# Gram products computed two samples per matmul, with the copies out of PSUM and the column unpacking re-laid for 64-partition halves

A Trainium2 kernel in raw Bass, reviewed for correctness before it was run.

## The reference

~~~python
import numpy as np
import jax
import jax.numpy as jnp
def _softmax(x, axis=-1):
    return jax.nn.softmax(x, axis=axis)
def _gelu(x):
    return jax.nn.gelu(x, approximate=True)
def _silu(x):
    return jax.nn.silu(x)
def _sigmoid(x):
    return jax.nn.sigmoid(x)
def _layernorm(x, axis=-1, eps=1e-05):
    m = jnp.mean(x, axis=axis, keepdims=True)
    v = jnp.var(x, axis=axis, keepdims=True)
    return (x - m) / jnp.sqrt(v + eps)
def _scatter_add(tgt, idx, src, axis=0):
    return tgt.at[idx].add(src)
def _segment_sum(src, seg, n):
    return jax.ops.segment_sum(src, seg, n)
kernel_name = 'mk_dlrm_tower_d1_rec_r8_8e6c21'
def setup_inputs(seed: int=0):
    np.random.seed(seed)
    _w = jnp.asarray
    def _rec_inputs():
        import jax
        import jax.numpy as jnp
        _tk = jax.random.key(seed)
        ids = jnp.stack([jax.random.randint(jax.random.fold_in(_tk, 200 + f), (2048,), 0, v, jnp.int32) for f, v in enumerate([12500, 1250, 12500, 125000, 12500, 12500, 1000, 1250, 1250, 1000, 1250, 12500, 1250, 12500, 12500, 1000, 1000, 1000, 1000, 12500, 1000, 1250, 1000, 1250, 1250, 1000])], axis=1)
        tbl_0 = 0.05 * jax.random.normal(jax.random.fold_in(_tk, 500 + 0), (12500, 128), jnp.float32)
        tbl_1 = 0.05 * jax.random.normal(jax.random.fold_in(_tk, 500 + 1), (1250, 128), jnp.float32)
        tbl_2 = 0.05 * jax.random.normal(jax.random.fold_in(_tk, 500 + 2), (12500, 128), jnp.float32)
        tbl_3 = 0.05 * jax.random.normal(jax.random.fold_in(_tk, 500 + 3), (125000, 128), jnp.float32)
        tbl_4 = 0.05 * jax.random.normal(jax.random.fold_in(_tk, 500 + 4), (12500, 128), jnp.float32)
        tbl_5 = 0.05 * jax.random.normal(jax.random.fold_in(_tk, 500 + 5), (12500, 128), jnp.float32)
        tbl_6 = 0.05 * jax.random.normal(jax.random.fold_in(_tk, 500 + 6), (1000, 128), jnp.float32)
        tbl_7 = 0.05 * jax.random.normal(jax.random.fold_in(_tk, 500 + 7), (1250, 128), jnp.float32)
        tbl_8 = 0.05 * jax.random.normal(jax.random.fold_in(_tk, 500 + 8), (1250, 128), jnp.float32)
        tbl_9 = 0.05 * jax.random.normal(jax.random.fold_in(_tk, 500 + 9), (1000, 128), jnp.float32)
        tbl_10 = 0.05 * jax.random.normal(jax.random.fold_in(_tk, 500 + 10), (1250, 128), jnp.float32)
        tbl_11 = 0.05 * jax.random.normal(jax.random.fold_in(_tk, 500 + 11), (12500, 128), jnp.float32)
        tbl_12 = 0.05 * jax.random.normal(jax.random.fold_in(_tk, 500 + 12), (1250, 128), jnp.float32)
        tbl_13 = 0.05 * jax.random.normal(jax.random.fold_in(_tk, 500 + 13), (12500, 128), jnp.float32)
        tbl_14 = 0.05 * jax.random.normal(jax.random.fold_in(_tk, 500 + 14), (12500, 128), jnp.float32)
        tbl_15 = 0.05 * jax.random.normal(jax.random.fold_in(_tk, 500 + 15), (1000, 128), jnp.float32)
        tbl_16 = 0.05 * jax.random.normal(jax.random.fold_in(_tk, 500 + 16), (1000, 128), jnp.float32)
        tbl_17 = 0.05 * jax.random.normal(jax.random.fold_in(_tk, 500 + 17), (1000, 128), jnp.float32)
        tbl_18 = 0.05 * jax.random.normal(jax.random.fold_in(_tk, 500 + 18), (1000, 128), jnp.float32)
        tbl_19 = 0.05 * jax.random.normal(jax.random.fold_in(_tk, 500 + 19), (12500, 128), jnp.float32)
        tbl_20 = 0.05 * jax.random.normal(jax.random.fold_in(_tk, 500 + 20), (1000, 128), jnp.float32)
        tbl_21 = 0.05 * jax.random.normal(jax.random.fold_in(_tk, 500 + 21), (1250, 128), jnp.float32)
        tbl_22 = 0.05 * jax.random.normal(jax.random.fold_in(_tk, 500 + 22), (1000, 128), jnp.float32)
        tbl_23 = 0.05 * jax.random.normal(jax.random.fold_in(_tk, 500 + 23), (1250, 128), jnp.float32)
        tbl_24 = 0.05 * jax.random.normal(jax.random.fold_in(_tk, 500 + 24), (1250, 128), jnp.float32)
        tbl_25 = 0.05 * jax.random.normal(jax.random.fold_in(_tk, 500 + 25), (1000, 128), jnp.float32)
        _rk = jax.random.fold_in(_tk, 7)
        r_dense_features = -0.000520686 + 1.00062 * jax.random.normal(jax.random.fold_in(_rk, 101), (2048, 128), jnp.float32)
        W_top1 = 0.0405887 * jax.random.normal(jax.random.fold_in(_tk, 801), (607, 512), jnp.float32)
        W_top2 = 0.0441942 * jax.random.normal(jax.random.fold_in(_tk, 802), (512, 256), jnp.float32)
        W_top3 = 0.0625 * jax.random.normal(jax.random.fold_in(_tk, 803), (256, 1), jnp.float32)
        b_top1 = jnp.zeros((512,), jnp.float32)
        b_top2 = jnp.zeros((256,), jnp.float32)
        return (r_dense_features, ids, tbl_0, tbl_1, tbl_2, tbl_3, tbl_4, tbl_5, tbl_6, tbl_7, tbl_8, tbl_9, tbl_10, tbl_11, tbl_12, tbl_13, tbl_14, tbl_15, tbl_16, tbl_17, tbl_18, tbl_19, tbl_20, tbl_21, tbl_22, tbl_23, tbl_24, tbl_25, W_top1, b_top1, W_top2, b_top2, W_top3)
    r_dense_features, ids, tbl_0, tbl_1, tbl_2, tbl_3, tbl_4, tbl_5, tbl_6, tbl_7, tbl_8, tbl_9, tbl_10, tbl_11, tbl_12, tbl_13, tbl_14, tbl_15, tbl_16, tbl_17, tbl_18, tbl_19, tbl_20, tbl_21, tbl_22, tbl_23, tbl_24, tbl_25, W_top1, b_top1, W_top2, b_top2, W_top3 = _rec_inputs()
    def _L0_rec_setup():
        import jax, jax.numpy as jnp
        import numpy as np
        B, F, D = (2048, 26, 128)
        key = jax.random.key(seed)
        k1, k2 = jax.random.split(key)
        dense_features = jax.random.normal(k1, (B, D), dtype=jnp.float32)
        sparse_values = jax.random.normal(k2, (B, F, D), dtype=jnp.float32)
        return {'dense_features': dense_features, 'sparse_values': sparse_values}
    _L0_rec_all = _L0_rec_setup()
    _L0_rec_in = {k: v for k, v in _L0_rec_all.items() if k in ()}
    del _L0_rec_all
    return {'r_dense_features': r_dense_features, 'ids': ids, 'tbl_0': tbl_0, 'tbl_1': tbl_1, 'tbl_2': tbl_2, 'tbl_3': tbl_3, 'tbl_4': tbl_4, 'tbl_5': tbl_5, 'tbl_6': tbl_6, 'tbl_7': tbl_7, 'tbl_8': tbl_8, 'tbl_9': tbl_9, 'tbl_10': tbl_10, 'tbl_11': tbl_11, 'tbl_12': tbl_12, 'tbl_13': tbl_13, 'tbl_14': tbl_14, 'tbl_15': tbl_15, 'tbl_16': tbl_16, 'tbl_17': tbl_17, 'tbl_18': tbl_18, 'tbl_19': tbl_19, 'tbl_20': tbl_20, 'tbl_21': tbl_21, 'tbl_22': tbl_22, 'tbl_23': tbl_23, 'tbl_24': tbl_24, 'tbl_25': tbl_25, 'W_top1': W_top1, 'b_top1': b_top1, 'W_top2': W_top2, 'b_top2': b_top2, 'W_top3': W_top3}
def reference(r_dense_features, ids, tbl_0, tbl_1, tbl_2, tbl_3, tbl_4, tbl_5, tbl_6, tbl_7, tbl_8, tbl_9, tbl_10, tbl_11, tbl_12, tbl_13, tbl_14, tbl_15, tbl_16, tbl_17, tbl_18, tbl_19, tbl_20, tbl_21, tbl_22, tbl_23, tbl_24, tbl_25, W_top1, b_top1, W_top2, b_top2, W_top3):
    import jax
    import jax.numpy as jnp
    def _L0_rec_ref(dense_features, sparse_values):
        import jax, jax.numpy as jnp
        import numpy as np
        B, F, D = (2048, 26, 128)
        sd = jnp.einsum('bfd,bd->bf', sparse_values, dense_features)
        ss = jnp.einsum('bfd,bgd->bfg', sparse_values, sparse_values)
        iu, ju = jnp.triu_indices(F, k=1)
        pairs = ss[:, iu, ju]
        return jnp.concatenate([dense_features, sd, pairs], axis=1)
    e = jnp.stack([tbl_0[ids[:, 0]], tbl_1[ids[:, 1]], tbl_2[ids[:, 2]], tbl_3[ids[:, 3]], tbl_4[ids[:, 4]], tbl_5[ids[:, 5]], tbl_6[ids[:, 6]], tbl_7[ids[:, 7]], tbl_8[ids[:, 8]], tbl_9[ids[:, 9]], tbl_10[ids[:, 10]], tbl_11[ids[:, 11]], tbl_12[ids[:, 12]], tbl_13[ids[:, 13]], tbl_14[ids[:, 14]], tbl_15[ids[:, 15]], tbl_16[ids[:, 16]], tbl_17[ids[:, 17]], tbl_18[ids[:, 18]], tbl_19[ids[:, 19]], tbl_20[ids[:, 20]], tbl_21[ids[:, 21]], tbl_22[ids[:, 22]], tbl_23[ids[:, 23]], tbl_24[ids[:, 24]], tbl_25[ids[:, 25]]], axis=1)
    z = _L0_rec_ref(r_dense_features, e)
    z = z.reshape(z.shape[0], -1)
    h = jnp.concatenate([z, r_dense_features], axis=1)
    h = jnp.maximum(h @ W_top1 + b_top1, 0.0)
    h = jnp.maximum(h @ W_top2 + b_top2, 0.0)
    y = h @ W_top3
    return y
_drawn_inputs = setup_inputs
def setup_inputs(seed=0):
    import zlib
    import numpy as np
    out = dict(_drawn_inputs(seed))
    spreads = {'b_top1': (0.0, 0.1), 'b_top2': (0.0, 0.1)}
    factors = {}
    for name, (base, spread) in spreads.items():
        noise = np.random.default_rng([zlib.crc32(name.encode()), seed]).standard_normal(out[name].shape)
        drawn = base * np.exp(spread * noise) if base else spread * noise
        out[name] = jnp.asarray(drawn.astype(out[name].dtype))
    for name, factor in factors.items():
        out[name] = (out[name] * factor).astype(out[name].dtype)
    return out
~~~

## The kernel before

This version passed the check below.

~~~python
from contextlib import ExitStack
import concourse.bass as bass
from concourse import mybir
F32 = mybir.dt.float32
F32R = mybir.dt.float32r
I32 = mybir.dt.int32
ALU = mybir.AluOpType
ACT = mybir.ActivationFunctionType
P = 128
LOOKED_UP = (6, 9, 15, 16, 17, 18, 20)
GATHERED = tuple(f for f in range(26) if f not in LOOKED_UP)
FEATURES = 1 + len(GATHERED) + len(LOOKED_UP)
ROWS = 1 + len(GATHERED)
LOOKUPS = len(LOOKED_UP)
PAIRS = FEATURES * (FEATURES - 1) // 2
LATER = FEATURES - 1
BANK = 512
TILES = 4
CHUNK = TILES * P
GROUP = 4
GROUPS = P // GROUP
TALL = GROUP * FEATURES
WIDE = GROUP * LATER
QUAD = 32
ACROSS = (GROUP - 1) * QUAD + QUAD - 4
TURN = BANK // P
TURNS = -(-ROWS // TURN)
UNIT_BANKS = 2
PER_BANK = BANK // WIDE
UNIT = UNIT_BANKS * PER_BANK
UNITS = GROUPS // UNIT
COLS_TURNS = -(-LATER // TURN)
K_PAIRS = 3
PK = PAIRS // K_PAIRS
K1 = 1 + K_PAIRS
K_ROWS = 8
HOTS = LOOKUPS * K_ROWS
H1_SLOTS = 2
HOT_SLOTS = 4
ID_SLOTS = 2
BLOCKS = {
    ("unit", 2, 0): 4, ("unit", 2, 1): 4, ("unit", 2, 2): 4, ("unit", 2, 3): 4,
    ("unit", 3, 0): 4, ("unit", 3, 1): 4, ("unit", 3, 2): 4, ("unit", 3, 3): 4,
    ("columns", 6): 4, ("pairs", 2): 4,
    ("layer1", 0): 4, ("layer1", 1): 4, ("layer1", 2): 4, ("layer1", 3): 4,
}
FIRST_HOTS = ("unit", 1, 2)
LATE = 4
assert sum(BLOCKS.values()) == HOTS and sum(n for step, n in BLOCKS.items() if step[0] == "unit") == LATE * K_ROWS
STEPS = ([("unit", t, u) for t in range(TILES) for u in range(UNITS)] + [("columns", g) for g in range(COLS_TURNS)]
         + [("pairs", k) for k in range(K_PAIRS)] + [("layer1", n) for n in range(4)])
LAYER2_AFTER = ((), (0,), (), (1, 2))
DMA = 16
def offset(row):
    return row * FEATURES - row * (row + 1) // 2
def turn_range(g):
    return g * TURN, min((g + 1) * TURN, ROWS)
def turns_before(u, awaited):
    if awaited and u >= UNITS - 1:
        return range(TURNS - 1, TURNS - 1 + (u == UNITS))
    return range(-(-u * TURNS // UNITS), min(-(-(u + 1) * TURNS // UNITS), TURNS))
def blocks_before(step):
    return sum(BLOCKS.get(before, 0) for before in STEPS[:STEPS.index(step)])
def blocks_after(*step):
    return range(blocks_before(step), blocks_before(step) + BLOCKS.get(step, 0))
def hots_after(*step):
    ahead = [min(n + HOT_SLOTS, HOTS) for n in (blocks_before(step), blocks_before(step) + BLOCKS.get(step, 0))]
    if STEPS.index(step) <= STEPS.index(FIRST_HOTS):
        return range(ahead[1] if step == FIRST_HOTS else 0)
    return range(ahead[0], ahead[1])
def dlrm_tower(nc, dense, ids, ids_t, tables, w1, b1, w2, b2, w3, out):
    B, D = dense.shape
    H1, H2 = w1.shape[1], w2.shape[1]
    N1, N2 = H1 // P, H2 // P
    chunks = B // CHUNK
    RK = tables[LOOKED_UP[0]].shape[0] // K_ROWS
    assert D == P and PK * K_PAIRS == PAIRS and B % CHUNK == 0
    assert all(tables[f].shape[0] == RK * K_ROWS for f in LOOKED_UP) and K_ROWS % HOT_SLOTS == 0
    first_pair, dense_again = D, D + PAIRS
    ALL_TURNS, ALL_UNITS = TILES * TURNS, TILES * UNITS
    COLS_STEPS = (-(-COLS_TURNS // 2), COLS_TURNS // 2)
    with ExitStack() as ctx:
        def sb(name, shape, dt=F32):
            return ctx.enter_context(nc.sbuf_tensor(name, shape, dt))
        def sem(name):
            return ctx.enter_context(nc.semaphore(name))
        ident = sb("ident", [P, P])
        w1_hi = sb("w1_hi", [P, K1, H1], F32R)
        w1_lo = sb("w1_lo", [P, K1, H1], F32R)
        w2_hi = sb("w2_hi", [P, N1, H2], F32R)
        w2_lo = sb("w2_lo", [P, N1, H2], F32R)
        w3_sb = sb("w3_sb", [P, N2])
        b1_sb = sb("b1_sb", [P, N1])
        b2_sb = sb("b2_sb", [P, N2])
        table_hi = sb("table_hi", [RK, LOOKUPS, K_ROWS, D], F32R)
        table_lo = sb("table_lo", [RK, LOOKUPS, K_ROWS, D], F32R)
        row_number = sb("row_number", [RK, K_ROWS])
        row_number_int = sb("row_number_int", [RK, K_ROWS], I32)
        index = sb("index", [P, TILES, 26], I32)
        rows = sb("rows", [P, TILES, ROWS, D])
        turned = sb("turned", [P, 2, GROUPS, TALL])
        table_ids = sb("table_ids", [RK, ID_SLOTS, CHUNK], I32)
        one_hot = sb("one_hot", [RK, HOT_SLOTS, CHUNK], F32R)
        looked_up = sb("looked_up", [P, LOOKUPS, CHUNK])
        input_hi = sb("input_hi", [P, K1, CHUNK], F32R)
        input_lo = sb("input_lo", [P, K1, CHUNK], F32R)
        gram = sb("gram", [P, TILES * GROUPS, LATER])
        h1_hi = sb("h1_hi", [P, H1_SLOTS, CHUNK], F32R)
        h1_lo = sb("h1_lo", [P, H1_SLOTS, CHUNK], F32R)
        h2 = sb("h2", [P, N2, CHUNK])
        pairs = turned[:, (TILES - 1) % 2].rearrange("p i f -> p (i f)")[:, 0:GROUP * PAIRS].rearrange("p (q f) -> p q f", q=GROUP)
        h1_whole = gram[:].rearrange("p a f -> p (a f)")[:, 0:N1 * CHUNK].rearrange("p (n b) -> p n b", n=N1)
        y = h2[0:1, 0, :]
        raw = [room[0:RK, n * K_ROWS * D:(n + 1) * K_ROWS * D]
               for room in (turned[:].rearrange("p a i f -> p (a i f)"), h2[:].rearrange("p n b -> p (n b)"))
               for n in range(room.shape[1] // (K_ROWS * D))][0:LOOKUPS]
        w1_raw = gram[:].rearrange("p a f -> p (a f)")[:, 0:(K1 + 1) * H1].rearrange("p (k n) -> p k n", k=K1 + 1)
        w2_raw = looked_up[:, LOOKUPS - 2:LOOKUPS].rearrange("p s b -> p (s b)")
        assert N1 * H2 == 2 * CHUNK
        turn_bank = [ctx.enter_context(nc.psum_tensor(f"turn_bank{i}", [P, TURN, P], F32)) for i in range(2)]
        gram_bank = [ctx.enter_context(nc.psum_tensor(f"gram_bank{i}", [P, UNIT_BANKS, BANK], F32)) for i in range(2)]
        late_bank = [ctx.enter_context(nc.psum_tensor(f"late_bank{i}", [P, BANK], F32)) for i in range(2)]
        ident_made = sem("ident_made")
        numbers_made = sem("numbers_made")
        numbers_ready = sem("numbers_ready")
        weights_loaded = sem("weights_loaded")
        table_loaded = [sem(f"table_loaded{s}") for s in range(LOOKUPS)]
        hi_made = sem("hi_made")
        lo_made = sem("lo_made")
        w1_merged = sem("w1_merged")
        w1_hi_made = sem("w1_hi_made")
        w1_lo_made = sem("w1_lo_made")
        w2_hi_made = sem("w2_hi_made")
        w2_lo_made = sem("w2_lo_made")
        index_loaded = [sem(f"index_loaded{t}") for t in range(TILES)]
        dense_loaded = [sem(f"dense_loaded{t}") for t in range(TILES)]
        ids_loaded = [sem(f"ids_loaded{s}") for s in range(LOOKUPS)]
        gathers_begun = sem("gathers_begun")
        gathered = [[sem(f"gathered{t}_{g}") for g in range(TURNS)] for t in range(TILES)]
        one_hot_made = sem("one_hot_made")
        one_hot_used = sem("one_hot_used")
        found_copied = sem("found_copied")
        found_placed = sem("found_placed")
        rows_turned = sem("rows_turned")
        rows_copied = sem("rows_copied")
        gram_done = sem("gram_done")
        gaps_cleared = sem("gaps_cleared")
        gram_copied = [sem(f"gram_copied{i}") for i in range(2)]
        cols_turned = sem("cols_turned")
        cols_copied = [sem(f"cols_copied{i}") for i in range(2)]
        pairs_turned = sem("pairs_turned")
        pairs_hi_made = sem("pairs_hi_made")
        pairs_split = sem("pairs_split")
        dense_hi_made = sem("dense_hi_made")
        dense_split = sem("dense_split")
        h1_summed = sem("h1_summed")
        h1_made = sem("h1_made")
        h1_hi_made = sem("h1_hi_made")
        h1_split = sem("h1_split")
        h1_used = sem("h1_used")
        h2_summed = sem("h2_summed")
        h2_made = sem("h2_made")
        y_summed = sem("y_summed")
        y_copied = sem("y_copied")
        stored = sem("stored")
        w1_rows = w1[first_pair:first_pair + PAIRS, :].rearrange("(k p) n -> p k n", p=PK)
        weight_loads = [
            (w1_raw[:, 0, :], w1[0:D, :]),
            (w1_raw[0:PK, 1:K1, :], w1_rows),
            (w1_raw[:, K1, :], w1[dense_again:dense_again + D, :]),
            (w2_raw.rearrange("p (k n) -> p k n", k=N1), w2.rearrange("(k p) n -> p k n", p=P)),
            (w3_sb[:], w3),
            (b1_sb[:], b1),
            (b2_sb[:], b2),
        ]
        index_tiles = ids.rearrange("(n p) f -> n p f", p=P)
        dense_tiles = dense.rearrange("(n p) d -> n p d", p=P)
        free_bank = [gram_bank[i][:, b, :] for b in range(UNIT_BANKS) for i in range(2)]
        whole_turn_bank = [turn_bank[i][:].rearrange("p f b -> p (f b)") for i in range(2)]
        cols_bank = [*whole_turn_bank, *free_bank, whole_turn_bank[0]]
        pairs_bank = free_bank[0:K_PAIRS]
        h1_bank = [late_bank[n % 2][:] for n in range(N1)]
        h2_bank = [free_bank[K_PAIRS], free_bank[0]]
        y_bank = late_bank[0][0:1, :]
        assert len(cols_bank) == COLS_TURNS and len(h2_bank) == N2 and len(LAYER2_AFTER) == N1
        def copy_products(engine, c, n):
            mine = int(engine is nc.scalar)
            copy = nc.scalar.copy if mine else nc.vector.tensor_copy
            engine.wait_ge(gram_done, c * ALL_UNITS + n + 1)
            of = gram_bank[mine][0:ACROSS, 0, 0:UNIT * LATER].rearrange("p (k f) -> p k f", k=UNIT)
            copy(gram[0:ACROSS, n * UNIT:(n + 1) * UNIT, :], of).then_inc(gram_copied[mine], 1)
        def copy_cols(engine, c, g):
            copy = nc.scalar.copy if g % 2 else nc.vector.tensor_copy
            if g < 2:
                engine.wait_ge(dense_split, (c + 2) * TILES)
            engine.wait_ge(cols_turned, c * COLS_TURNS + g + 1)
            for i in range(g * TURN, min((g + 1) * TURN, LATER)):
                of = cols_bank[g][:, i % TURN * P:(i % TURN + 1) * P].rearrange("p (q f) -> p q f", q=GROUP)
                last = copy(pairs[:, :, offset(i):offset(i + 1)], of[:, :, i + 1:FEATURES])
            last.then_inc(cols_copied[g % 2], 1)
        def found_bank(s):
            return late_bank[s % 2][:] if s < LATE else whole_turn_bank[(s + 1) % 2]
        def height(k):
            return P if k == 0 else PK
        block = ctx.enter_context(nc.Block())
        @block.sync
        def _(sp):
            def load_tile(c, t):
                sp.wait_ge(rows_copied, c * ALL_TURNS + (t + 1) * TURNS)
                of = bass.ds(c * TILES + t, 1)
                sp.dma_start(index[:, t, :], index_tiles[of].rearrange("n p f -> p (n f)")).then_inc(index_loaded[t], DMA)
                sp.dma_start(rows[:, t, 0, :], dense_tiles[of].rearrange("n p d -> p (n d)")).then_inc(dense_loaded[t], DMA)
            def load_ids(c, s):
                if s >= ID_SLOTS:
                    sp.wait_ge(one_hot_made, c * HOTS + (s - ID_SLOTS + 1) * K_ROWS)
                sp.dma_start(table_ids[:, s % ID_SLOTS, :],
                             ids_t[LOOKED_UP[s], bass.ds(c * CHUNK, CHUNK)].partition_broadcast(RK)).then_inc(ids_loaded[s], DMA)
            def store(c):
                sp.wait_ge(y_copied, c + 2)
                sp.dma_start(out[bass.ds(c * CHUNK, CHUNK), :].rearrange("b n -> n b"), y).then_inc(stored, DMA)
            load_tile(0, 0)
            for s in range(LOOKUPS):
                sp.dma_start(raw[s], tables[LOOKED_UP[s]].rearrange("(p k) d -> p (k d)", k=K_ROWS)).then_inc(table_loaded[s], DMA)
                if s < ID_SLOTS:
                    load_ids(0, s)
                if s == 2:
                    load_tile(0, 1)
            load_ids(0, ID_SLOTS)
            for to, of in weight_loads:
                sp.dma_start(to, of).then_inc(weights_loaded, DMA)
            for s in range(ID_SLOTS + 1, LOOKUPS):
                load_ids(0, s)
            for t in range(2, TILES):
                load_tile(0, t)
            with sp.Fori(1, chunks) as c:
                load_tile(c, 0)
                sp.wait_ge(one_hot_made, c * HOTS)
                for s in range(ID_SLOTS):
                    load_ids(c, s)
                load_tile(c, 1)
                load_tile(c, 2)
                load_ids(c, ID_SLOTS)
                load_tile(c, 3)
                for s in range(ID_SLOTS + 1, LOOKUPS):
                    load_ids(c, s)
                store(c - 1)
            store(chunks - 1)
            sp.wait_ge(stored, (chunks + 1) * DMA)
        @block.gpsimd
        def _(pool):
            pool.memset(ident[:], 0.0).then_inc(ident_made, 1)
            pool.iota(row_number_int[:], pattern=[[1, K_ROWS]], base=0, channel_multiplier=K_ROWS).then_inc(numbers_made, 1)
            pool.wait_ge(ident_made, 1)
            pool.affine_select(out=ident[:], in_=ident[:], compare_op=ALU.not_equal, fill=1.0, base=0,
                               pattern=[[-1, P]], channel_multiplier=1).then_inc(ident_made, 1)
            with pool.Fori(0, chunks) as c:
                for t in range(TILES):
                    pool.wait_ge(index_loaded[t], (c + 1) * DMA)
                    pool.sem_inc(gathers_begun, 1)
                    for n, f in enumerate(GATHERED):
                        pool.indirect_dma_start(
                            out=rows[:, t, n + 1, :], out_offset=None, in_=tables[f],
                            in_offset=bass.IndirectOffsetOnAxis(ap=index[:, t, f:f + 1], axis=0),
                        ).then_inc(gathered[t][(n + 1) // TURN], DMA)
        @block.tensor
        def _(pe):
            def look_up(c, blocks):
                for n in blocks:
                    s, k = divmod(n, K_ROWS)
                    if k == 0 and s >= LATE:
                        pe.wait_ge(rows_copied, (c + 1) * ALL_TURNS)
                    if k == 0 and s >= 2:
                        pe.wait_ge(found_copied, (c + 1) * LOOKUPS + s - 1)
                    pe.wait_ge(one_hot_made, c * HOTS + n + 1)
                    hot = one_hot[:, n % HOT_SLOTS, :]
                    bank = found_bank(s)
                    pe.matmul(bank, table_hi[:, s, k, :], hot, start=k == 0, stop=False)
                    pe.matmul(bank, table_lo[:, s, k, :], hot, start=False, stop=k == K_ROWS - 1).then_inc(one_hot_used, 1)
            def turn_rows(c, t, turns):
                for g in turns:
                    n = t * TURNS + g
                    f0, f1 = turn_range(g)
                    if g == 0:
                        pe.wait_ge(dense_loaded[t], (c + 1) * DMA)
                        pe.wait_ge(found_copied, (c + 2) * LOOKUPS)
                    pe.wait_ge(gathered[t][g], (c + 1) * DMA * (f1 - f0 - (g == 0)))
                    pe.wait_ge(rows_copied, (c + 1) * ALL_TURNS + n - 1)
                    for f in range(f0, f1):
                        last = pe.transpose(turn_bank[n % 2][:, f - f0, :], rows[:, t, f, :], ident[:])
                    last.then_inc(rows_turned, 1)
            def products(c, t, u):
                if u == 0:
                    pe.wait_ge(rows_copied, (c + 1) * ALL_TURNS + (t + 1) * TURNS)
                    pe.wait_ge(found_placed, (c + 1) * TILES + t + 1)
                n = t * UNITS + u
                pe.wait_ge(gram_copied[n % 2], (c + 1) * (ALL_UNITS // 2) + n // 2)
                for k in range(UNIT):
                    for q in range(GROUP):
                        sample = turned[:, t % 2, u * UNIT + k, q * FEATURES:(q + 1) * FEATURES]
                        last = pe.matmul(gram_bank[n % 2][q * QUAD:q * QUAD + FEATURES, 0, k * LATER:(k + 1) * LATER],
                                         sample, sample[:, 0:LATER], start=True, stop=True)
                last.then_inc(gram_done, 1)
            def turn_products(c, g):
                if g == 0:
                    for i in range(2):
                        pe.wait_ge(gram_copied[i], (c + 2) * (ALL_UNITS // 2))
                if g == COLS_TURNS - 1:
                    pe.wait_ge(cols_copied[0], c * COLS_STEPS[0] + 1)
                for i in range(g * TURN, min((g + 1) * TURN, LATER)):
                    last = pe.transpose(cols_bank[g][:, i % TURN * P:i % TURN * P + ACROSS], gram[0:ACROSS, :, i],
                                        ident[0:ACROSS, 0:ACROSS])
                last.then_inc(cols_turned, 1)
            def turn_pairs(c, k):
                if k == 0:
                    for i in range(2):
                        pe.wait_ge(cols_copied[i], (c + 1) * COLS_STEPS[i])
                to = pairs_bank[k][0:PK, :].rearrange("p (t q i) -> p q t i", q=GROUP, i=GROUPS)
                for q in range(GROUP):
                    last = pe.transpose(to[:, q], pairs[:, q, k * PK:(k + 1) * PK], ident[:])
                last.then_inc(pairs_turned, 1)
            def add_layer1(c, n, k):
                p, cols = height(k), slice(n * P, (n + 1) * P)
                for w, x in ((w1_hi, input_hi), (w1_hi, input_lo), (w1_lo, input_hi)):
                    last = pe.matmul(h1_bank[n], w[0:p, k, cols], x[0:p, k, :],
                                     start=k == 0 and x is input_hi and w is w1_hi, stop=k == K1 - 1 and w is w1_lo)
                return last
            def dense_ahead(c, n, more):
                if n == 0:
                    pe.wait_ge(dense_split, (c + 2) * TILES)
                    pe.wait_ge(y_copied, c + 1)
                if more:
                    pe.wait_ge(found_copied, (c + 2) * LOOKUPS + LATE - 1 + n)
                add_layer1(c, n, 0)
            def layer1(c, n):
                if n >= 2:
                    pe.wait_ge(h1_made, (c + 1) * N1 + n - 1)
                for k in range(int(n < 2), K1):
                    if n == 0:
                        pe.wait_ge(pairs_split, c * K_PAIRS + k)
                    last = add_layer1(c, n, k)
                last.then_inc(h1_summed, 1)
            def layer2(c, k):
                pe.wait_ge(h1_split, c * N1 + k + 1)
                for n in range(N2):
                    for w, x in ((w2_hi, h1_hi), (w2_hi, h1_lo), (w2_lo, h1_hi)):
                        last = pe.matmul(h2_bank[n], w[:, k, n * P:(n + 1) * P], x[:, k % H1_SLOTS, :],
                                         start=k == 0 and x is h1_hi and w is w2_hi, stop=k == N1 - 1 and w is w2_lo)
                    if k == N1 - 1:
                        last.then_inc(h2_summed, 1)
                    elif n == N2 - 1:
                        last.then_inc(h1_used, 1)
            def layer3(c):
                for k in range(N2):
                    pe.wait_ge(h2_made, (c + 1) * N2 + k + 1)
                    last = pe.matmul(y_bank, w3_sb[:, k:k + 1], h2[:, k, :], start=k == 0, stop=k == N2 - 1)
                last.then_inc(y_summed, 1)
            def work_off(c, more):
                for t in range(TILES):
                    awaited = not more and t == TILES - 2
                    for u in range(UNITS):
                        if t + 1 < TILES:
                            turn_rows(c, t + 1, turns_before(u, awaited))
                        products(c, t, u)
                        if more:
                            if blocks_before(("unit", t, u)) == 0:
                                pe.wait_ge(y_copied, c + 1)
                            look_up(c + 1, blocks_after("unit", t, u))
                    if awaited:
                        turn_rows(c, t + 1, turns_before(UNITS, awaited))
                dense_ahead(c, 0, more)
                for g in range(COLS_TURNS):
                    turn_products(c, g)
                    if more:
                        if g == COLS_TURNS - 1:
                            pe.wait_ge(cols_copied[1], c * COLS_STEPS[1] + 1)
                        look_up(c + 1, blocks_after("columns", g))
                for k in range(K_PAIRS):
                    turn_pairs(c, k)
                    if more:
                        look_up(c + 1, blocks_after("pairs", k))
                dense_ahead(c, 1, more)
                for n in range(N1):
                    layer1(c, n)
                    if more:
                        look_up(c + 1, blocks_after("layer1", n))
                    for k in LAYER2_AFTER[n]:
                        layer2(c, k)
                if more:
                    turn_rows(c + 1, 0, range(0, 2))
                layer2(c, N1 - 1)
                if more:
                    turn_rows(c + 1, 0, range(2, TURNS))
                layer3(c)
            for s in range(LOOKUPS):
                pe.wait_ge(lo_made, s + 1)
                look_up(0, range(s * K_ROWS, (s + 1) * K_ROWS))
            pe.wait_ge(ident_made, 2)
            pe.wait_ge(gaps_cleared, 2)
            turn_rows(0, 0, range(TURNS))
            pe.wait_ge(weights_loaded, len(weight_loads) * DMA)
            pe.wait_ge(w1_lo_made, K1)
            pe.wait_ge(w2_lo_made, 1)
            with pe.Fori(0, chunks - 1) as c:
                work_off(c, True)
            work_off(chunks - 1, False)
        @block.scalar
        def _(act):
            def copy_found(c, blocks):
                for n in blocks:
                    s = n // K_ROWS
                    if n == 0:
                        act.wait_ge(found_placed, (c + 1) * TILES)
                    if n % K_ROWS == K_ROWS - 1:
                        act.wait_ge(one_hot_used, (c + 1) * HOTS + n + 1)
                        bank = found_bank(s)
                        nc.scalar.copy(looked_up[:, s, :], bank).then_inc(found_copied, 1)
            def copy_rows(c, t, turns):
                for g in turns:
                    n = t * TURNS + g
                    if g == 0:
                        act.wait_ge(dense_split, (c + 1) * TILES + t - 1)
                    act.wait_ge(rows_turned, c * ALL_TURNS + n + 1)
                    f0, f1 = turn_range(g)
                    to = turned[:, t % 2].rearrange("p i (q f) -> p f q i", q=GROUP)
                    of = turn_bank[n % 2][:, 0:f1 - f0, :].rearrange("p f (q i) -> p f q i", q=GROUP)
                    nc.scalar.copy(to[:, f0:f1], of).then_inc(rows_copied, 1)
            def copy_pairs(c, k):
                act.wait_ge(pairs_turned, c * K_PAIRS + k + 1)
                nc.scalar.copy(input_hi[0:PK, 1 + k, :], pairs_bank[k][0:PK, :]).then_inc(pairs_hi_made, 1)
            def relu1(c, n):
                act.wait_ge(h1_summed, c * N1 + n + 1)
                nc.scalar.activation(h1_whole[:, n, :], h1_bank[n], ACT.Relu,
                                     bias=b1_sb[:, n:n + 1]).then_inc(h1_made, 1)
            def relu2(c, n):
                if n == 0:
                    act.wait_ge(stored, (c + 1) * DMA)
                act.wait_ge(h2_summed, c * N2 + n + 1)
                nc.scalar.activation(h2[:, n, :], h2_bank[n], ACT.Relu,
                                     bias=b2_sb[:, n:n + 1]).then_inc(h2_made, 1)
            def copy_output(c):
                act.wait_ge(y_summed, c + 1)
                nc.scalar.copy(y, y_bank).then_inc(y_copied, 1)
            def work_off(c, more):
                for t in range(TILES):
                    awaited = not more and t == TILES - 2
                    for u in range(UNITS):
                        if t + 1 < TILES:
                            copy_rows(c, t + 1, turns_before(u, awaited))
                        if u % 2:
                            copy_products(act, c, t * UNITS + u)
                        if more:
                            copy_found(c + 1, blocks_after("unit", t, u))
                    if awaited:
                        copy_rows(c, t + 1, turns_before(UNITS, awaited))
                for g in range(COLS_TURNS):
                    if g % 2:
                        copy_cols(act, c, g)
                    if more:
                        copy_found(c + 1, blocks_after("columns", g))
                for k in range(K_PAIRS):
                    copy_pairs(c, k)
                    if more:
                        copy_found(c + 1, blocks_after("pairs", k))
                for n in range(N1):
                    relu1(c, n)
                    if more:
                        copy_found(c + 1, blocks_after("layer1", n))
                if more:
                    copy_rows(c + 1, 0, range(0, 2))
                for n in range(N2):
                    relu2(c, n)
                if more:
                    copy_rows(c + 1, 0, range(2, TURNS))
                copy_output(c)
            act.sem_inc(rows_copied, ALL_TURNS)
            act.sem_inc(found_copied, LOOKUPS)
            act.sem_inc(found_placed, TILES)
            act.sem_inc(gram_copied[1], ALL_UNITS // 2)
            act.sem_inc(h1_made, N1)
            act.sem_inc(h2_made, N2)
            act.sem_inc(y_copied, 1)
            act.sem_inc(stored, DMA)
            for s in range(LOOKUPS):
                act.wait_ge(table_loaded[s], DMA)
                nc.scalar.copy(table_hi[:, s].rearrange("p k d -> p (k d)"), raw[s]).then_inc(hi_made, 1)
            for s in range(LOOKUPS):
                if s == LOOKUPS - 2:
                    act.wait_ge(w2_lo_made, 1)
                copy_found(0, range(s * K_ROWS, (s + 1) * K_ROWS))
                if s == LOOKUPS - 3:
                    act.wait_ge(w1_merged, 1)
                    nc.scalar.copy(w2_hi[:].rearrange("p k n -> p (k n)"), w2_raw).then_inc(w2_hi_made, 1)
                    for k in range(K1):
                        nc.scalar.copy(w1_hi[0:height(k), k], w1_raw[0:height(k), k]).then_inc(w1_hi_made, 1)
            act.wait_ge(lo_made, LOOKUPS)
            act.wait_ge(w1_lo_made, K1)
            copy_rows(0, 0, range(TURNS))
            with act.Fori(0, chunks - 1) as c:
                work_off(c, True)
            work_off(chunks - 1, False)
        @block.vector
        def _(dve):
            def one_hots(c, blocks):
                for n in blocks:
                    s, k = divmod(n, K_ROWS)
                    if k == 0:
                        dve.wait_ge(ids_loaded[s], (c + 1) * DMA)
                    dve.wait_ge(one_hot_used, (c + 1) * HOTS + n - HOT_SLOTS + 1)
                    nc.vector.tensor_tensor(one_hot[:, n % HOT_SLOTS, :], table_ids[:, s % ID_SLOTS, :],
                                            row_number[:, k:k + 1].broadcast_to([RK, CHUNK]), ALU.is_equal).then_inc(one_hot_made, 1)
            def copy(to, of):
                return nc.vector.tensor_tensor(to, of, of, ALU.max)
            def place_found(c, t):
                dve.wait_ge(found_copied, (c + 2) * LOOKUPS)
                if t >= 2:
                    dve.wait_ge(gram_done, c * ALL_UNITS + (t - 1) * UNITS)
                to = turned[:, t % 2].rearrange("p i (q f) -> p f q i", q=GROUP)[:, ROWS:FEATURES]
                of = looked_up[:, :, t * P:(t + 1) * P].rearrange("p s (q i) -> p s q i", q=GROUP)
                copy(to, of).then_inc(found_placed, 1)
            def split_dense(c, t):
                samples = slice(t * P, (t + 1) * P)
                dense_t = turned[:, t % 2].rearrange("p i (q f) -> p f q i", q=GROUP)[:, 0]
                hi, lo = (part[:, 0, samples].rearrange("p (q i) -> p q i", q=GROUP) for part in (input_hi, input_lo))
                copy(hi, dense_t).then_inc(dense_hi_made, 1)
                dve.wait_ge(dense_hi_made, c * TILES + t + 1)
                nc.vector.tensor_tensor(lo, dense_t, hi.bitcast(F32), ALU.subtract).then_inc(dense_split, 1)
            def split_pairs(c, k):
                dve.wait_ge(pairs_hi_made, c * K_PAIRS + k + 1)
                nc.vector.tensor_tensor(input_lo[0:PK, 1 + k, :], pairs_bank[k][0:PK, :],
                                        input_hi[0:PK, 1 + k, :].bitcast(F32), ALU.subtract).then_inc(pairs_split, 1)
            def split_h1(c, n, more):
                if n >= H1_SLOTS:
                    dve.wait_ge(h1_used, c * (N1 - 1) + n - H1_SLOTS + 1)
                dve.wait_ge(h1_made, (c + 1) * N1 + n + 1)
                of_whole = copy if more else nc.vector.tensor_copy
                of_whole(h1_hi[:, n % H1_SLOTS, :], h1_whole[:, n, :]).then_inc(h1_hi_made, 1)
                dve.wait_ge(h1_hi_made, c * N1 + n + 1)
                nc.vector.tensor_tensor(h1_lo[:, n % H1_SLOTS, :], h1_whole[:, n, :],
                                        h1_hi[:, n % H1_SLOTS, :].bitcast(F32), ALU.subtract).then_inc(h1_split, 1)
            def work_off(c, more):
                place_found(c, 0)
                place_found(c, 1)
                for t in range(TILES):
                    for u in range(UNITS):
                        if u % 2 == 0:
                            copy_products(dve, c, t * UNITS + u)
                        if u == 0 and 0 < t < TILES - 1:
                            place_found(c, t + 1)
                        if u + 1 == UNITS:
                            split_dense(c, t)
                        if more:
                            one_hots(c + 1, hots_after("unit", t, u))
                for g in range(COLS_TURNS):
                    if g % 2 == 0:
                        copy_cols(dve, c, g)
                    if more:
                        one_hots(c + 1, hots_after("columns", g))
                for k in range(K_PAIRS):
                    split_pairs(c, k)
                    if more:
                        one_hots(c + 1, hots_after("pairs", k))
                for n in range(N1):
                    if more:
                        one_hots(c + 1, hots_after("layer1", n))
                    split_h1(c, n, more)
            dve.sem_inc(gram_copied[0], ALL_UNITS // 2)
            dve.sem_inc(one_hot_used, HOTS)
            dve.sem_inc(dense_split, TILES)
            for i in range(2):
                nc.vector.memset(gram_bank[i][:, 0, 0:UNIT * WIDE // GROUP], 0.0).then_inc(gaps_cleared, 1)
            dve.wait_ge(numbers_made, 1)
            nc.vector.tensor_copy(row_number[:], row_number_int[:]).then_inc(numbers_ready, 1)
            dve.wait_ge(numbers_ready, 1)
            one_hots(0, range(HOT_SLOTS))
            for s in range(LOOKUPS):
                dve.wait_ge(hi_made, s + 1)
                nc.vector.tensor_tensor(table_lo[:, s].rearrange("p k d -> p (k d)"), raw[s],
                                        table_hi[:, s].rearrange("p k d -> p (k d)").bitcast(F32), ALU.subtract).then_inc(lo_made, 1)
                one_hots(0, range(max(HOT_SLOTS, s * K_ROWS), (s + 1) * K_ROWS))
                if s == LOOKUPS - 3:
                    dve.wait_ge(weights_loaded, len(weight_loads) * DMA)
                    nc.vector.tensor_tensor(w1_raw[:, 0], w1_raw[:, 0], w1_raw[:, K1], ALU.add).then_inc(w1_merged, 1)
                if s == LOOKUPS - 1:
                    dve.wait_ge(w2_hi_made, 1)
                    nc.vector.tensor_tensor(w2_lo[:].rearrange("p k n -> p (k n)"), w2_raw,
                                            w2_hi[:].rearrange("p k n -> p (k n)").bitcast(F32), ALU.subtract).then_inc(w2_lo_made, 1)
                    for k in range(K1):
                        dve.wait_ge(w1_hi_made, k + 1)
                        nc.vector.tensor_tensor(w1_lo[0:height(k), k], w1_raw[0:height(k), k],
                                                w1_hi[0:height(k), k].bitcast(F32), ALU.subtract).then_inc(w1_lo_made, 1)
            dve.wait_ge(w1_lo_made, K1)
            dve.wait_ge(lo_made, LOOKUPS)
            with dve.Fori(0, chunks - 1) as c:
                work_off(c, True)
            work_off(chunks - 1, False)
_TABLES = [f"tbl_{i}" for i in range(26)]
_INS = ["r_dense_features", "ids", *_TABLES, "W_top1", "b_top1", "W_top2", "b_top2", "W_top3"]
_BY_PARTITION = ("b_top1", "b_top2", "W_top3")
def _rows_by_slot(d):
    at = {}
    for a in range(FEATURES):
        for b in range(a + 1, FEATURES):
            at[a, b] = d + len(at)
    table = [0] + [1 + f for f in GATHERED + LOOKED_UP]
    order = [at[tuple(sorted((table[a], table[b])))] for a in range(FEATURES) for b in range(a + 1, FEATURES)]
    return list(range(d)) + order + list(range(d + PAIRS, d + PAIRS + d))
def kernel(**inputs):
    import numpy as _np
    import concourse.bacc as _bacc
    from concourse import mybir as _mybir
    from concourse.bass_utils import run_bass_kernel_spmd as _run
    nc = _bacc.Bacc("TRN2", target_bir_lowering=False, num_devices=1, dynamic_dma_scratch_size=8192)
    given = {name: _np.asarray(inputs[name]) for name in _INS}
    for name in _BY_PARTITION:
        given[name] = given[name].reshape(-1, P).T
    given["W_top1"] = given["W_top1"][_rows_by_slot(given["r_dense_features"].shape[1])]
    given["ids_by_table"] = given["ids"].T
    arrays, args = {}, {}
    for name, a in given.items():
        a = _np.ascontiguousarray(a)
        arrays[f"in_{name}_dram"] = a
        args[name] = nc.dram_tensor(f"in_{name}_dram", a.shape, _mybir.dt.from_np(a.dtype), kind="ExternalInput").ap()
    shape = (given["r_dense_features"].shape[0], 1)
    out = nc.dram_tensor("out_0_dram", shape, F32, kind="ExternalOutput").ap()
    dlrm_tower(nc, args["r_dense_features"], args["ids"], args["ids_by_table"], [args[n] for n in _TABLES],
               args["W_top1"], args["b_top1"], args["W_top2"], args["b_top2"], args["W_top3"], out)
    r = _run(nc, [arrays], core_ids=[0])
    return r.results[0]["out_0_dram"]
~~~

## The change

The products step issued one small fp32 matmul per sample, each in its own 32-partition strip. This version feeds two samples as one stationary operand of 54 columns and one moving operand of 52 columns. The matmul count per unit therefore falls from 32 to 16, and the outputs start at partitions 0 and 64. Only the two diagonal blocks of each result are wanted. The copy out of PSUM first takes the second sample's columns for all rows, then overwrites the first sample's rows with the first sample's columns, and `copy_cols` picks the rows from the new positions.

~~~diff
--- before.py
+++ after.py
@@ -20,10 +20,12 @@
 GROUP = 4
 GROUPS = P // GROUP
 TALL = GROUP * FEATURES
 WIDE = GROUP * LATER
-QUAD = 32
-ACROSS = (GROUP - 1) * QUAD + QUAD - 4
+HALF = 64
+HALF_TALL, HALF_WIDE = GROUP // 2 * FEATURES, GROUP // 2 * LATER
+ACROSS = HALF + HALF_TALL
+SECOND, FIRST = [slice(0, ACROSS)], [slice(h * HALF, h * HALF + FEATURES) for h in range(2)]
 TURN = BANK // P
 TURNS = -(-ROWS // TURN)
 UNIT_BANKS = 2
 PER_BANK = BANK // WIDE
@@ -144,8 +146,9 @@
         rows_turned = sem("rows_turned")
         rows_copied = sem("rows_copied")
         gram_done = sem("gram_done")
         gaps_cleared = sem("gaps_cleared")
+        second_copied = [sem(f"second_copied{i}") for i in range(2)]
         gram_copied = [sem(f"gram_copied{i}") for i in range(2)]
         cols_turned = sem("cols_turned")
         cols_copied = [sem(f"cols_copied{i}") for i in range(2)]
         pairs_turned = sem("pairs_turned")
@@ -186,18 +189,25 @@
         def copy_products(engine, c, n):
             mine = int(engine is nc.scalar)
             copy = nc.scalar.copy if mine else nc.vector.tensor_copy
             engine.wait_ge(gram_done, c * ALL_UNITS + n + 1)
-            of = gram_bank[mine][0:ACROSS, 0, 0:UNIT * LATER].rearrange("p (k f) -> p k f", k=UNIT)
-            copy(gram[0:ACROSS, n * UNIT:(n + 1) * UNIT, :], of).then_inc(gram_copied[mine], 1)
+            of = gram_bank[mine][:, 0, 0:UNIT * HALF_WIDE].rearrange("p (k r f) -> p r k f", k=UNIT, r=GROUP // 2)
+            to = gram[:, n * UNIT:(n + 1) * UNIT, :]
+            for rows_of in SECOND:
+                copy(to[rows_of], of[rows_of, 1]).then_inc(second_copied[mine], 1)
+            engine.wait_ge(second_copied[mine], c * ALL_UNITS // 2 + n // 2 + 1)
+            for rows_of in FIRST:
+                last = copy(to[rows_of], of[rows_of, 0])
+            last.then_inc(gram_copied[mine], 1)
         def copy_cols(engine, c, g):
             copy = nc.scalar.copy if g % 2 else nc.vector.tensor_copy
             if g < 2:
                 engine.wait_ge(dense_split, (c + 2) * TILES)
             engine.wait_ge(cols_turned, c * COLS_TURNS + g + 1)
             for i in range(g * TURN, min((g + 1) * TURN, LATER)):
-                of = cols_bank[g][:, i % TURN * P:(i % TURN + 1) * P].rearrange("p (q f) -> p q f", q=GROUP)
-                last = copy(pairs[:, :, offset(i):offset(i + 1)], of[:, :, i + 1:FEATURES])
+                of = cols_bank[g][:, i % TURN * P:(i % TURN + 1) * P].rearrange("p (h f) -> p h f", h=2)[:, :, 0:HALF_TALL]
+                of = of.rearrange("p h (r f) -> p h r f", f=FEATURES)[:, :, :, i + 1:FEATURES]
+                last = copy(pairs[:, :, offset(i):offset(i + 1)].rearrange("p (h r) f -> p h r f", h=2), of)
             last.then_inc(cols_copied[g % 2], 1)
         def found_bank(s):
             return late_bank[s % 2][:] if s < LATE else whole_turn_bank[(s + 1) % 2]
         def height(k):
@@ -294,12 +304,13 @@
                     pe.wait_ge(found_placed, (c + 1) * TILES + t + 1)
                 n = t * UNITS + u
                 pe.wait_ge(gram_copied[n % 2], (c + 1) * (ALL_UNITS // 2) + n // 2)
                 for k in range(UNIT):
-                    for q in range(GROUP):
-                        sample = turned[:, t % 2, u * UNIT + k, q * FEATURES:(q + 1) * FEATURES]
-                        last = pe.matmul(gram_bank[n % 2][q * QUAD:q * QUAD + FEATURES, 0, k * LATER:(k + 1) * LATER],
-                                         sample, sample[:, 0:LATER], start=True, stop=True)
+                    for h in range(2):
+                        two = turned[:, t % 2, u * UNIT + k, h * HALF_TALL:(h + 1) * HALF_TALL]
+                        last = pe.matmul(gram_bank[n % 2][h * HALF:h * HALF + HALF_TALL, 0, k * HALF_WIDE:(k + 1) * HALF_WIDE],
+                                         two, two.rearrange("p (r f) -> p r f", f=FEATURES)[:, :, 0:LATER],
+                                         start=True, stop=True)
                 last.then_inc(gram_done, 1)
             def turn_products(c, g):
                 if g == 0:
                     for i in range(2):
~~~

## The check

The check is the build for the chip, then a run in the instruction-level simulator with its race detector on. The run must end, and the outputs must be finite and agree with the reference within bounds. The ways it can end:

A. it passes
B. a data race: two accesses to the same memory (SBUF, PSUM or DRAM) that nothing orders, a PSUM bank conflict among them
C. a semaphore race: a wait that different increments can meet, or an increment or clear that is not ordered with a wait and can change what the wait sees
D. deadlock or hang: instructions wait on each other for ever, whether the build finds the cycle, the simulator stops, or the run times out
E. NaN or inf turns up in an output or on the way
F. wrong values: finite, but they differ from the reference by more than the check allows
G. a read of memory that was never written or still holds another tile's data, or an access out of bounds
H. the build refuses the kernel: no space, an operand or instruction that the hardware rules do not allow, or a check of the builder such as low-precision accumulation
I. the chip stops the program with an error

## The review, before the run

**Numbers.** FEATURES = 27, LATER = 26, HALF_TALL = 54, HALF_WIDE = 52, ACROSS = 118, UNIT = 8, UNITS = 4, ALL_UNITS = 16.

**PSUM gaps (highest risk).** The matmuls write `gram_bank[n % 2][h * HALF:h * HALF + HALF_TALL, 0, k * HALF_WIDE:(k + 1) * HALF_WIDE]`. That is partitions 0–53 and 64–117, columns 0–415. Partitions 54–63 are never a matmul output.

The copy uses `SECOND = [slice(0, ACROSS)]`, so it reads partitions 0–117, gap included. It reads columns k·52+26 to k·52+51 for k = 0..7.

Only the start-up memset fills the gap: `nc.vector.memset(gram_bank[i][:, 0, 0:UNIT * WIDE // GROUP], 0.0)`. Its width is 8·104//4 = 208 columns, which fitted the old 8·26 layout. The new layout spans UNIT·HALF_WIDE = 416 columns.
- For k = 0..3 the last column read is 207, so the gap reads zero.
- For k = 4..7 the reads cover columns 234–259, 286–311, 338–363 and 390–415, which the memset does not reach.

Nothing else writes there before the first unit. Start-up `look_up` uses `late_bank` and `turn_bank`, and `turn_rows` uses `turn_bank`. The other users of `gram_bank` (`cols_bank`, `pairs_bank`, `h2_bank`) run after all 16 units of chunk 0.

The first SECOND copy therefore reads 10·4·26 = 1040 never-written fp32 values, which the simulator holds as NaN. It stores them in `gram[54:64, 4:8, :]`. FIRST rewrites only partitions 0–26 and 64–90, so they stay.

`turn_products` then takes `gram[0:ACROSS, :, i]` against `ident[0:ACROSS, 0:ACROSS]`. The Trainium skill's TensorE page gives a PE transpose as `in.T @ identity`. Evaluated that way, 0·NaN spoils every column of the affected rows. `copy_cols` skips the gap columns, which helps only if the transpose is pure data movement. A NaN check on the copy stops the run earlier still.

**Order of the two copies.** SECOND and FIRST overlap in `gram`. They are ordered by `engine.wait_ge(second_copied[mine], c * ALL_UNITS // 2 + n // 2 + 1)`. Each engine makes 8 SECOND copies per chunk, and the waits run 8c+1 to 8c+8, so the counts match. The floor division on a loop value is new here and carries a small build risk.

**`gram_copied`.** It is incremented once per unit, after the last FIRST copy, so PE cannot overwrite a bank that either copy still reads. DVE uses bank 0 and ACT uses bank 1, so the engines do not collide.

**Block selection.** Row r·27+f must meet column r·26+j. Rows 0–26 and 64–90 get r = 0, and rows 27–53 and 91–117 get r = 1. Correct.

**`copy_cols`.** Splitting 128 columns by h = 2, keeping 54 and splitting by FEATURES gives columns 64h+27r+f. The destination splits q as (h r), matching `two`, which starts at h·54. Both sides are [128, 2, 2, 26−i]. Safe.

**Matmul legality.** 54 output partitions start at 0 or 64, N is 52, and the 416 columns fit one bank. The moving operand is 3-D and the output 2-D; `turn_pairs` already mixes ranks. Every product has `start=True, stop=True`, so written-bits do not matter.

**Reuse of `gram` across chunks.** `gram_done` still follows the previous `turn_products` in PE order, and follows `split_h1` through `found_placed`. Partitions 118–127 keep old data that nobody reads as products.

**Semaphores.** Two are added, far below 256.

**Least trusted.** The untouched memset: 208 columns cleared where 416 are read. The cause is a read of never-written PSUM, and with NaN-filled memory it should surface as NaN.

Chances: A 6%, B 2%, C 1%, D 1%, E 52%, F 2%, G 31%, H 5%, I 0%.

Forecast: E.

## The result

The version read memory that it had not written, or went out of bounds.

~~~text
RuntimeError: Attempt to read data for psum tensor gram_bank0 (id: 3) accessed memory that's partially uninitialized
~~~

## The repair

A later version passed the same check. Against the failing version:

~~~diff
--- before.py
+++ after.py
@@ -578,7 +578,7 @@
             dve.sem_inc(one_hot_used, HOTS)
             dve.sem_inc(dense_split, TILES)
             for i in range(2):
-                nc.vector.memset(gram_bank[i][:, 0, 0:UNIT * WIDE // GROUP], 0.0).then_inc(gaps_cleared, 1)
+                nc.vector.memset(gram_bank[i][:, 0, 0:UNIT * HALF_WIDE], 0.0).then_inc(gaps_cleared, 1)
             dve.wait_ge(numbers_made, 1)
             nc.vector.tensor_copy(row_number[:], row_number_int[:]).then_inc(numbers_ready, 1)
             dve.wait_ge(numbers_ready, 1)
~~~

## Why

**The fault.** The change doubled the width of each product block in PSUM but left the start-up clear at the old width. A unit holds `UNIT` = 8 products per partition half, and each is now `HALF_WIDE` = 52 columns wide, so the matmuls fill columns 0–415. The clear is still `nc.vector.memset(gram_bank[i][:, 0, 0:UNIT * WIDE // GROUP], 0.0)`, which is 8·104//4 = 208 columns. In the version before, a unit was `UNIT * LATER` = 8·26 = 208 columns, so the same expression fitted exactly.

**Why the clear is needed.** The matmuls write `gram_bank[n % 2][h * HALF:h * HALF + HALF_TALL, 0, ...]`, which is partitions 0–53 and 64–117. The first copy of a unit reads `SECOND = [slice(0, ACROSS)]`, partitions 0–117 in one access. Partitions 54–63 lie inside that access and no product matmul writes them. Before chunk 0's units, only the memset does.

**How the message arises.**
1. DVE clears columns 0–207 of bank 0 of `gram_bank0` and `gram_bank1`.
2. PE runs unit 0 of tile 0 into `gram_bank0` and increments `gram_done`.
3. DVE's `copy_products` for n = 0 passes its wait and issues the SECOND copy with `of[rows_of, 1]`. It reads columns k·52+26 to k·52+51.
4. For k = 3 the last column is 207, which is cleared. For k = 4 to 7 the columns are 234–259, 286–311, 338–363 and 390–415. There the ten gap partitions were never written: 10·4·26 = 1040 elements.

The rest of the access is written, so the tool says "partially uninitialized". `gram_bank0` fits DVE's copy of n = 0. ACT's copy of n = 1 has the same hole in `gram_bank1`, but waits for one more `gram_done`.

The start-up look-ups and row transposes use `late_bank` and `turn_bank`. The column transposes, pair transposes and layer 2, which reuse these banks, come after all 16 units of chunk 0.

**The repair.** One line changes: the memset becomes `0:UNIT * HALF_WIDE`, 416 columns on all partitions. It covers every element the SECOND copy reads, so the read is cured and not merely hidden. The gap rows in `gram` then hold zeros in chunk 0. In later chunks the gap holds written leftovers from the bank's other users, and `copy_cols` drops transposed columns 54–63 with `[:, :, 0:HALF_TALL]`.

The version with only this line changed passed. So the paired matmuls, the SECOND/FIRST order with `second_copied`, the new `copy_cols` view and the floor division in the wait needed no change to pass the check.

Narrowing SECOND to partitions 0–53 and 64–117 instead (not run) would leave `gram[54:64]` unfilled by the copies, while `turn_products` still reads `gram[0:ACROSS, :, i]`. The start-up loads into `w1_raw` together cover only 2560 of the 3328 floats per partition, so that transpose would read some unwritten SBUF; nothing shown settles whether the check refuses such a read.

**Not settled.** The message gives no instruction, column or partition; the place within the bank comes from counting. The run stopped at the read, so it does not show whether the gap's values would have reached an output.

## On a chip

Probably harmless on a chip as long as the leftover PSUM bytes are finite: the Trainium skill's PSUM page says a fresh process reads 0.0 and that later kernels find the previous kernel's data, and the code's `copy_cols` discards the gap columns. If the leftovers were NaN or infinity, harm would depend on whether an fp32 PE transpose multiplies them by the identity's zeros, which nothing shown settles.

## The review in hindsight

The review named the cause exactly: the untouched memset of 208 columns, the 416 now in use, the gap at partitions 54–63, the blocks k = 4..7 and the first SECOND copy. It then forecast E with 52% and gave G 31%, and the result is G.

The wrong step is "with NaN-filled memory it should surface as NaN", together with "A NaN check on the copy stops the run earlier still". It assumed that the simulator would let the copy read the bytes and object only to their value. The review's own previous clause said "The cause is a read of never-written PSUM". The question was how the run fails first, and the read comes before any NaN can be stored in `gram` or carried by `turn_products`. A tool that follows which PSUM elements are written refuses at the access itself. The access also mixes written and unwritten partitions of one PSUM tensor, which fits the message's "partially uninitialized".

Its findings on the semaphore counts, block selection, `copy_cols` view and floor division are borne out: the repaired version passed with them unchanged.

## What to carry to other kernels

When a change widens or moves the layout of a PSUM buffer, recompute every clear that fills its gaps, even one far from the edited lines: compare the cleared columns and partitions with what the readers take, not with what the matmuls write. A copy that spans unwritten partitions is refused at the read here, even if a later step throws those rows away. A clear whose width is an expression in old layout constants can still build after the layout has changed, so work it out in numbers.
